# A change to a kernel

A Trainium2 kernel in raw Bass. Each change is traced through the code before it is run; then its result is given, and at the end why.

## The inputs

From the reference program:

~~~python
kernel_name = 'mk_decoder_preln_d2_seqx_r4_46f1f1'
~~~

The reference program's inputs, by name, type and shape:

~~~text
x: float32 [4, 512, 256]
ctx_1024: float32 [4, 1601, 256]
mask_BxSxS2_bk1: bool [4, 512, 1601]
L0_attn_W_qkv: float32 [256, 2048]
L0_attn_W_z: float32 [256, 1024]
L0_attn_W_b: float32 [256, 16]
L0_attn_W_a: float32 [256, 16]
L0_attn_dt_bias: float32 [16]
L0_attn_A_log: float32 [16]
L0_attn_conv_w: float32 [2048, 4]
L0_attn_norm_w: float32 [64]
L0_attn_W_out: float32 [1024, 256]
L0_xattn_Wq: float32 [256, 1024]
L0_xattn_bq: float32 [1024]
L0_xattn_Wk: float32 [256, 1024]
L0_xattn_bk: float32 [1024]
L0_xattn_Wv: float32 [256, 1024]
L0_xattn_bv: float32 [1024]
L0_xattn_Wo: float32 [1024, 256]
L0_xattn_bo: float32 [256]
L0_ffn_w1_w: float32 [1024, 256]
L0_ffn_w1_s: float32 [1024]
L0_ffn_w2_w: float32 [1024, 256]
L0_ffn_w2_s: float32 [1024]
L0_ffn_h1_w: float32 [1024, 1024]
L0_ffn_h1_s: float32 [1024]
L0_ffn_h2_w: float32 [1024, 1024]
L0_ffn_h2_s: float32 [1024]
L0_ffn_w3_w: float32 [256, 1024]
L0_ffn_w3_s: float32 [256]
L1_attn_ln1_g: float32 [256]
L1_attn_ln1_b: float32 [256]
L1_attn_W_in: float32 [256, 1024]
L1_attn_b_in: float32 [1024]
L1_attn_conv_w: float32 [512, 4]
L1_attn_conv_b: float32 [512]
L1_attn_W_xp: float32 [512, 48]
L1_attn_W_dt: float32 [16, 512]
L1_attn_b_dt: float32 [512]
L1_attn_A_log: float32 [512, 16]
L1_attn_D_skip: float32 [512]
L1_attn_W_out: float32 [512, 256]
L1_attn_b_out: float32 [256]
L1_attn_ln2_g: float32 [256]
L1_attn_ln2_b: float32 [256]
L1_attn_W_si: float32 [256, 256]
L1_attn_b_si: float32 [256]
L1_attn_gates: float32 [16, 3]
L1_attn_alpha: float32 [16]
L1_attn_W_so: float32 [256, 256]
L1_attn_b_so: float32 [256]
L1_xattn_W_q: float32 [256, 256]
L1_xattn_b_q: float32 [256]
L1_xattn_W_k: float32 [256, 256]
L1_xattn_b_k: float32 [256]
L1_xattn_W_v: float32 [256, 256]
L1_xattn_b_v: float32 [256]
L1_xattn_W_o: float32 [256, 256]
L1_xattn_b_o: float32 [256]
L1_ffn_router_w: float32 [8, 256]
L1_ffn_W1: float32 [8, 256, 1024]
L1_ffn_b1: float32 [8, 1024]
L1_ffn_W2: float32 [8, 1024, 256]
L1_ffn_b2: float32 [8, 256]
~~~

## The kernel

This version passes the check below. Parts that the changes do not touch are left out, as marked.

~~~python
from contextlib import ExitStack
import numpy as np
import concourse.bass as bass
from concourse import mybir
ALU = mybir.AluOpType
ACT = mybir.ActivationFunctionType
AX = mybir.AxisListType.X
F32 = mybir.dt.float32
F32R = mybir.dt.float32r
BF16 = mybir.dt.bfloat16
U8 = mybir.dt.uint8
I32 = mybir.dt.int32
P = 128
# ... lines 14 to 16 left out
TB = T // P
# ... lines 18 to 22 left out
class Scope:
# ... lines 24 to 32 left out
    def sb(self, name, shape, dt=F32):
        return self.stack.enter_context(self.nc.sbuf_tensor(f"{self.name}_{name}", shape, dt))
    def ps(self, name, shape, dt=F32):
        return self.stack.enter_context(self.nc.psum_tensor(f"{self.name}_{name}", shape, dt))
# ... lines 37 to 53 left out
def constants(nc, c):
    with Scope(nc, "const") as s:
# ... lines 56 to 59 left out
        def _(pool):
            nc.gpsimd.memset(c.ident[:], 0.0).then_inc(made, 1)
# ... lines 62 to 64 left out
            nc.gpsimd.affine_select(out=c.ident[:], in_=c.ident[:], compare_op=ALU.not_equal, fill=1.0,
# ... lines 66 to 70 left out
def layernorm(nc, c, name, src, dst, gain=None, shift=None, keep=None):
    GROUPS = NT // 4
    with Scope(nc, name) as s:
# ... lines 74 to 78 left out
        turned_ps = [s.ps(f"turned{k}", [P, DC, 512]) for k in range(2)]
# ... lines 80 to 83 left out
        turned = s.sem("turned")
# ... lines 85 to 89 left out
        def _(dve):
# ... lines 91 to 99 left out
            for g in range(GROUPS):
                if g >= 2 and keep is None:
                    dve.wait_ge(turned, g - 1)
# ... lines 103 to 107 left out
        def _(act):
            act.wait_ge(stats_ready, 1)
            nc.scalar.activation(std[:], mv[:, :, 1], ACT.Sqrt, bias=c.eps[:]).then_inc(std_ready, 1)
            for g in range(GROUPS):
                act.wait_ge(turned, g + 1)
                for d in range(DC):
                    last = nc.scalar.activation(dst[:, d, g * 512:(g + 1) * 512], turned_ps[g % 2][:, d, :], ACT.Identity,
# ... lines 115 to 118 left out
        def _(pe):
            for g in range(GROUPS):
# ... lines 121 to 123 left out
                for d in range(DC):
                    for t in range(4):
                        last = nc.tensor.transpose(turned_ps[g % 2][:, d, t * P:(t + 1) * P],
                                                   rows(4 * g + t)[:, d * P:(d + 1) * P], c.ident[:])
                last.then_inc(turned, 1)
HV, HK, DK = 16, 8, 64
CONV = 4
CT = 32
CP = 2 * CT
NU = T // CT
# ... lines 134 to 141 left out
def lay_gated_delta_net(a, rows, cols):
    p, f = np.arange(P)[:, None], np.arange(CT)[None, :]
    t, full = p % CT, np.arange(P)[None, :]
# ... lines 145 to 149 left out
    twice = np.arange(2 * CT)[None, :]
    f2, mine = twice % CT, p // CT % 2 == twice // CT
    levels = [mine & (t >> s + 1 == f2 >> s + 1) & (t >> s & 1 == 0) & (f2 >> s & 1 == 1) for s in range(LEVELS)]
    same = p // CT == full // CT
    marks = [*levels, mine, mine & (t == f2), t <= f, np.where(f < t, np.float32(NEG), np.float32(0.0)), p // CT == np.arange(B)[None, :],
# ... lines 155 to 168 left out
def gated_delta_net(nc, c):
    with Scope(nc, "gd") as s:
        k = Gates()
        k.rows = nc.dram_tensor("gd_rows", [B, T, ROW], F32).ap()
        marks = s.sb("marks", [P, LEVELS * CP + 2 * CP + 2 * CT + B + 2 * P])
# ... lines 174 to 179 left out
        k.mine, k.one, k.upto, k.never, k.batch, k.upto_all, k.same = mark(CP), mark(CP), mark(CT), mark(CT), mark(B), mark(P), mark(P)
        k.g, k.nG, k.eG, k.kob = (s.sb(n, [P, NU, HV]) for n in ("g", "nG", "eG", "kob"))
# ... lines 182 to 186 left out
def project_rows(nc, c, k):
    NS = B * NM
    NZT = TB * NZ
    with Scope(nc, "gp") as s:
# ... lines 191 to 257 left out
        turned = [s.ps(f"turned{n}", [P, TB, P]) for n in range(2)]
# ... lines 259 to 300 left out
        def _(act):
            def last_tap(i):
# ... lines 303 to 305 left out
                nc.scalar.activation(conv[:, i % 3, :], proj[i % 3][:], ACT.Copy, scale=convw[:, i % NM, CONV - 1:CONV]).then_inc(tap_ready, 1)
# ... lines 307 to 311 left out
            def turn_copy(i):
# ... lines 313 to 316 left out
                nc.scalar.activation(tile[:, gi % 4, :, m * P:(m + 1) * P], turned[i % 2][:], ACT.Copy).then_inc(tr_copied, 1)
# ... lines 318 to 370 left out
        def _(dve):
# ... lines 372 to 401 left out
            for i in range(NS):
# ... lines 403 to 418 left out
                if i == LOG_AT:
# ... lines 420 to 422 left out
                    nc.vector.scalar_tensor_tensor(out=k.nG[:], in0=soft[:, :, 0:HV], scalar=-1.0, in1=G_ps, op0=ALU.mult,
                                                   op1=ALU.subtract).then_inc(nG_ready, 1)
                    dve.wait_ge(nG_ready, 1)
                    nc.vector.tensor_tensor(kob_log[:], end_ps, k.nG[:], ALU.add).then_inc(nG_ready, 1)
# ... lines 427 to 431 left out
        def _(pe):
# ... lines 433 to 442 left out
            def turn_tile(i):
# ... lines 444 to 446 left out
                for t in range(TB):
                    last = nc.tensor.transpose(turned[i % 2][:, t, :], act_ct[:, i % 3, t * P:(t + 1) * P], c.ident[:])
# ... lines 449 to 460 left out
            def chunk_gates():
                pe.wait_ge(loaded, LOADS)
                for u in range(NU):
                    for d in range(DC):
                        for b in range(B):
                            tokens = c.xnT[:, d, b * T + u * CT:b * T + (u + 1) * CT]
                            last = nc.tensor.matmul(misc[b * CT:(b + 1) * CT, u * 2 * HV:(u + 1) * 2 * HV], tokens, wba[:, d, :],
# ... lines 468 to 475 left out
            def decays():
                pe.wait_ge(by_batch_ready, 2)
                pe.wait_ge(nG_ready, 2)
                for e in range(2):
                    last = nc.tensor.matmul(misc[e * DK:(e + 1) * DK, :], c.ones[:, 0:DK], by_batch[:, e].rearrange("p c b h -> p (c b h)"),
                                            start=True, stop=True)
                last.then_inc(dec_ready, 1)
            for i in range(NS):
                project(i)
                if i >= 3:
                    turn_tile(i - 3)
                if i % 2 == 1:
                    gate_tile(i // 2)
                if i == BA_AT:
                    chunk_gates()
                if i == SUM_AT:
                    sums()
                if i == DEC_AT:
                    decays()
            for i in range(NS - 3, NS):
                turn_tile(i)
def chunks(nc, c, k):
    HG = HV // 2
    OG = HV * DK // P
    q4 = [slice(b * CT, (b + 1) * CT) for b in range(B)]
    e2 = [slice(e * DK, (e + 1) * DK) for e in range(2)]
    pairs = [slice(w * CP, (w + 1) * CP) for w in range(2)]
    ITERATIONS = range(-1, NU + 3)
    with Scope(nc, "gd_c") as s:
        wout = s.sb("wout", [P, OG, D])
        norm_w = s.sb("norm_w", [P, 1])
# ... lines 507 to 514 stand in the diff
        PT = s.sb("PT", [P, 3, HV, CP])
        X = s.sb("X", [P, 2, HV, CP])
        XT = s.sb("XT", [P, HV, CP])
        XT0 = s.sb("XT0", [P, HV, CP])
        Y = s.sb("Y", [P, HV, CP])
        TT = s.sb("TT", [P, HV, CP])
        Bm = s.sb("Bm", [P, HV, DK])
        U = s.sb("U", [P, HV, DK])
        Uk = s.sb("Uk", [P, HV, DK])
        S = s.sb("S", [P, B * HG, DK])
        Sd = s.sb("Sd", [P, B * HG, DK])
        o = s.sb("o", [P, HV, DK])
        osq = s.sb("osq", [P, HV, DK])
        og = s.sb("og", [P, 2, HV, DK])
        ss = s.sb("ss", [P, 2, HV])
        std = s.sb("std", [P, 2, HV])
        rstd = s.sb("rstd", [P, 2, HV])
        oT = c.xnT[:].rearrange("p a (m t) -> p (a m) t", t=B * P).rearrange("p m (b t) -> p m b t", b=B)
        RING = 3
        ring = [s.ps(f"ring{n}", [P, 2, 512]) for n in range(RING)]
        lev = [s.ps(f"lev{n}", [P, HG, CP]) for n in range(2)]
# ... lines 536 to 540 left out
        ring_ready = s.sem("ring_ready")
        act_taken = s.sem("act_taken")
# ... lines 543 to 556 left out
        Ug_ready = s.sem("Ug_ready")
# ... lines 558 to 562 left out
        ss_ready = s.sem("ss_ready")
        std_ready = s.sem("std_ready")
        rstd_ready = s.sem("rstd_ready")
        og_ready = s.sem("og_ready")
        on_ready = s.sem("on_ready")
        block = s.block()
        LOADS = 2 * 16
        def unit(n):
            return 0 <= n < NU
        def outs_of(n):
            g = (n - 6) // 4
            return g if n % 4 == 2 and 0 <= g < NU // 4 else None
        turn, uses, nth, taken = {}, [], {}, {}
        ACT_TAKES = ("keys", "u", "E", "oT")
        def taker(use):
            return act_taken if use[0] in ACT_TAKES else dve_taken
        def take(*use):
            turn[use] = len(turn)
            uses.append(use)
            taken[taker(use)] = taken.get(taker(use), 0) + (B if use[0] == "E" else 1)
            nth[use] = taken[taker(use)]
# ... lines 584 to 598 stand in the diff
            if unit(n - 1):
                take("o", n - 1)
                take("s", n - 1, 0)
            if outs_of(n) is not None:
                take("out", outs_of(n), 2)
            if unit(n - 1):
                take("s", n - 1, 1)
            if outs_of(n) is not None:
                take("out", outs_of(n), 3)
            if unit(n - 2):
                take("oT", n - 2)
        def bank(*use):
            return ring[turn[use] % RING]
        def flat(*use):
            return bank(*use)[:].rearrange("p a n -> p (a n)")
        def by_heads(*use):
            return flat(*use).rearrange("p (h d) -> p h d", d=DK)
        def grams(u, which):
            w = bank("gram", u)[:].rearrange("p e (q w) -> p (e q) w", q=4)[:, :, which * CP:(which + 1) * CP]
            return w.unsqueeze(2).broadcast_to([P, HK, 2, CP])
        by_key = lambda w: w.rearrange("p (h r) t -> p h r t", r=2)
        by_batch = lambda w: w.rearrange("p h (b t) -> p h b t", b=2)
        per_head = lambda w, u, n: w[:, u, :].unsqueeze(2).broadcast_to([P, HV, n])
        each_head = lambda m, n: m.unsqueeze(1).broadcast_to([P, HV, n])
        columns = lambda w: w.rearrange("p h t -> p (h t)")
        def lev_count(n, level, what, g):
            return n * 4 * (LEVELS - 1) + (level - 1) * 4 + 2 * "YW".index(what) + g + 1
# ... lines 626 to 638 left out
        def _(sp):
            sp.dma_start(wout[:], c.dram["gd_wout"]).then_inc(loaded, 16)
            sp.dma_start(norm_w[:], c.dram["gd_norm"]).then_inc(loaded, 16)
            def load_qk(u):
                if u >= 3:
                    sp.wait_ge(ring_ready, turn["s", u - 3, 1] + 1)
                sp.dma_start(qk[:, u % 3], k.rows[:, u * CT:(u + 1) * CT, 0:VAT]).then_inc(qk_loaded[u % 3], 16)
            def load_vg(u):
                if u >= 2:
                    sp.wait_ge(Bm_ready, 2 * u - 2)
                    sp.wait_ge(og_ready, u - 1)
                sp.dma_start(vg[:, u % 2], k.rows[:, u * CT:(u + 1) * CT, VAT:ROW]).then_inc(vg_loaded[u % 2], 16)
            load_qk(0)
            load_qk(1)
            for u in range(NU):
                load_vg(u)
                if u + 2 < NU:
                    load_qk(u + 2)
        @block.gpsimd
        def _(pool):
            def decay_rows(u):
# ... lines 660 to 665 stand in the diff
                    pool.wait_ge(lev_ready, lev_count(u - 1, 1, "W", 1))
                    pool.wait_ge(X0_ready, u)
                even = odd_heads(XT0[:], 0)
                nc.gpsimd.tensor_tensor(even, odd_heads(N[:], 0), each_odd(k.levels[:, 0, :], 0), ALU.mult).then_inc(N0_ready, 1)
                pool.wait_ge(N0_ready, u + 1)
                nc.gpsimd.tensor_tensor(even, each_odd(k.one, 0), even, ALU.subtract).then_inc(XT0_ready, 1)
            def by_level(u, level):
                pool.wait_ge(N_ready, u + 1)
                if u:
                    pool.wait_ge(lev_ready, lev_count(u - 1, level, "Y", 1))
                nc.gpsimd.tensor_tensor(odd_heads(Ns[:, level - 1], level), odd_heads(N[:], level), each_odd(k.levels[:, level, :], level),
                                        ALU.mult).then_inc(Ns_ready, 1)
            def decayed_state(u):
                pool.wait_ge(S_ready, 1)
                if u:
                    pool.wait_ge(dve_taken, nth["s", u - 1, 1])
                nc.gpsimd.tensor_tensor(Sd[:], S[:], k.dec[:, u, :].unsqueeze(2).broadcast_to([P, B * HG, DK]), ALU.mult).then_inc(Sd_ready, 1)
            def gated(u):
                pool.wait_ge(dve_taken, nth["o", u])
                pool.wait_ge(vg_loaded[u % 2], u // 2 * 16 + 16)
                if u >= 2:
                    pool.wait_ge(ring_ready, turn["oT", u - 2] + 1)
                nc.gpsimd.tensor_tensor(og[:, u % 2], o[:], vg[:, u % 2, HV * DK:].rearrange("p (h d) -> p h d", d=DK), ALU.mult).then_inc(og_ready, 1)
            def normed(u):
                pool.wait_ge(rstd_ready, u + 1)
                pool.wait_ge(og_ready, u + 1)
                nc.gpsimd.tensor_tensor(og[:, u % 2], og[:, u % 2], per_head(rstd, u % 2, DK), ALU.mult).then_inc(on_ready, 1)
            nc.gpsimd.memset(eps[:], 1e-6).then_inc(eps_ready, 1)
            nc.gpsimd.memset(E[:], 0.0).then_inc(E_cleared, 1)
            decay_rows(0)
            nc.gpsimd.memset(S[:], 0.0).then_inc(S_ready, 1)
            nc.gpsimd.tensor_copy(XT0[:], each_head(k.one, CP)).then_inc(XT0_cleared, 1)
# ... lines 698 to 700 left out
            for n in ITERATIONS:
                if unit(n - 1):
                    decayed_state(n - 1)
                if unit(n - 2):
                    normed(n - 2)
                if unit(n):
                    by_level(n, 3)
                    by_level(n, 4)
                if unit(n + 1):
                    first_blocks(n + 1)
                    by_level(n + 1, 1)
                    by_level(n + 1, 2)
                if unit(n - 1):
                    gated(n - 1)
                if unit(n + 2):
                    decay_rows(n + 2)
        @block.scalar
        def _(act):
            def y_copy(n, level):
                for g in range(2):
                    act.wait_ge(lev_ready, lev_count(n, level, "Y", g))
# ... lines 722 to 728 stand in the diff
                    act.wait_ge(Uk_ready, u)
                nc.scalar.activation(columns(U[:]), flat("u", u), ACT.Copy).then_inc(act_taken, 1)
            def decays(u):
                act.wait_ge(ring_ready, turn["E", u] + 1)
                act.wait_ge(E_cleared, 1)
                if u:
                    act.wait_ge(dve_taken, nth["gram", u - 1])
                for b in range(B):
                    nc.scalar.activation(E[q4[b], :, b % 2 * CT:(b % 2 + 1) * CT], bank("E", u)[q4[b], 0, :].rearrange("p (h t) -> p h t", t=CT),
                                         ACT.Exp).then_inc(act_taken, 1)
            def square(u):
                act.wait_ge(dve_taken, nth["o", u])
                if u:
                    act.wait_ge(ss_ready, u)
                nc.scalar.activation(osq[:], o[:], ACT.Square).then_inc(osq_ready, 1)
            def deviations(u):
                act.wait_ge(ss_ready, u + 1)
                nc.scalar.activation(std[:, u % 2, :], ss[:, u % 2, :], ACT.Sqrt, bias=eps[:], scale=1.0 / DK).then_inc(std_ready, 1)
            def turned_rows(u):
                act.wait_ge(ring_ready, turn["oT", u] + 1)
                if u % 4 == 0 and u:
                    act.wait_ge(ring_ready, turn["out", u // 4 - 1, B - 1] + 1)
                nc.scalar.activation(oT[:, :, :, u % 4 * CT:(u % 4 + 1) * CT],
                                     flat("oT", u).rearrange("p (m b t) -> p m b t", m=OG, b=B), ACT.Copy).then_inc(act_taken, 1)
            act.wait_ge(eps_ready, 1)
            for n in ITERATIONS:
                if unit(n):
# ... lines 756 to 767 stand in the diff
                    square(n - 1)
                if unit(n):
                    y_copy(n, 4)
                if unit(n - 1):
                    deviations(n - 1)
                if unit(n - 2):
                    turned_rows(n - 2)
        @block.vector
        def _(dve):
            def update(n, level):
                for g in range(2):
                    mine = group[g]
                    dve.wait_ge(lev_ready, lev_count(n, level, "W", g))
                    nc.vector.tensor_tensor(X[:, n % 2, mine, :], X[:, n % 2, mine, :], lev[g][:], ALU.subtract).then_inc(X_ready, 1)
                    dve.wait_ge(X_ready, x_count(n, level, g))
                    nc.vector.transpose(columns(XT[:, mine, :]), columns(X[:, n % 2, mine, :])).then_inc(XT_ready, 1)
            def finish(n):
                if n:
                    dve.wait_ge(ring_ready, turn["u", n - 1] + 1)
                for g in range(2):
# ... lines 788 to 790 left out
            def right_sides(u):
                dve.wait_ge(ring_ready, turn["KS", u] + 1)
                if u:
                    dve.wait_ge(ring_ready, turn["u", u - 1] + 1)
                nc.vector.tensor_tensor(Bm[:], by_heads("KS", u), per_head(k.eG, u, DK), ALU.mult).then_inc(dve_taken, 1)
                dve.wait_ge(dve_taken, nth["KS", u])
# ... lines 797 to 801 left out
            def from_state(u):
                dve.wait_ge(ring_ready, turn["QS", u] + 1)
# ... lines 804 to 806 left out
                nc.vector.tensor_tensor(o[:], by_heads("QS", u), per_head(k.eG, u, DK), ALU.mult).then_inc(dve_taken, 1)
            def output(u):
                dve.wait_ge(ring_ready, turn["o", u] + 1)
                dve.wait_ge(dve_taken, nth["QS", u])
                nc.vector.tensor_tensor(o[:], by_heads("o", u), o[:], ALU.add).then_inc(dve_taken, 1)
            def decayed_solution(u):
                dve.wait_ge(act_taken, nth["u", u])
                if u:
                    dve.wait_ge(ring_ready, turn["s", u - 1, 1] + 1)
                nc.vector.tensor_tensor(Uk[:], U[:], per_head(k.kob, u, DK), ALU.mult).then_inc(Uk_ready, 1)
            def products(u):
                dve.wait_ge(ring_ready, turn["gram", u] + 1)
                dve.wait_ge(act_taken, nth["E", u])
# ... lines 820 to 822 left out
                nc.vector.tensor_tensor(by_key(N[:]), grams(u, 0), by_key(E[:]), ALU.mult).then_inc(N_ready, 1)
                nc.vector.tensor_tensor(by_key(PT[:, u % 3]), grams(u, 1), by_key(E[:]), ALU.mult).then_inc(dve_taken, 1)
# ... lines 825 to 837 left out
            def new_state(u, half):
# ... lines 839 to 842 left out
                nc.vector.tensor_tensor(columns(S[:, mine, :]), columns(Sd[:, mine, :]), flat("s", u, half), ALU.add).then_inc(dve_taken, 1)
# ... lines 844 to 886 left out
        def _(pe):
# ... lines 888 to 906 left out
                                                    start=True, stop=True)
                    last.then_inc(lev_ready, 1)
            def w_products(n, level):
                for g in range(2):
                    pe.wait_ge(Y_ready, y_count(n, level, g))
                    if level > 1:
                        pe.wait_ge(XT_ready, x_count(n, level - 1, g))
                    for j in range(HG):
                        h = g * HG + j
                        for rows in pairs:
                            y, x = Y[rows, h, :], (XT if level > 1 else XT0)[rows, h, :]
                            left, right = (x, y) if level < LEVELS - 1 else (y, x)
                            last = nc.tensor.matmul(lev[g][rows, j, :], left, right, start=True, stop=True)
                    last.then_inc(lev_ready, 1)
            def against_state(what, u):
                pe.wait_ge(S_ready, 1)
                if u:
                    pe.wait_ge(dve_taken, nth["s", u - 1, 1])
                pe.wait_ge(act_taken, nth["keys", u])
                await_bank(what, u)
                for q in range(4):
# ... lines 928 to 934 stand in the diff
                pe.wait_ge(qk_loaded[u % 3], u // 3 * 16 + 16)
                await_bank("keys", u)
                for a in range(8):
                    at = (HK * DK if a < 4 else 0) + a % 4 * P
                    last = nc.tensor.transpose(bank("keys", u)[:, a // 4, a % 4 * P:(a % 4 + 1) * P], qk[:, u % 3, at:at + P], c.ident[:])
                last.then_inc(ring_ready, 1)
            def solve(u):
                pe.wait_ge(TT_ready, 2 * u + 2)
                pe.wait_ge(Bm_ready, 2 * u + 2)
                await_bank("u", u)
                for j in range(HG):
                    for e in range(2):
                        h = e * HG + j
                        for rows in pairs:
# ... lines 949 to 967 stand in the diff
                last.then_inc(ring_ready, 1)
            def outputs(u):
                pe.wait_ge(act_taken, nth["u", u])
                pe.wait_ge(dve_taken, nth["gram", u])
                await_bank("o", u)
                for j in range(HG):
                    for e in range(2):
                        h = e * HG + j
                        for rows in pairs:
                            last = nc.tensor.matmul(bank("o", u)[rows, e, j * DK:(j + 1) * DK], PT[rows, u % 3, h, :], U[rows, h, :], start=True, stop=True)
                last.then_inc(ring_ready, 1)
            def new_state(u, half):
                if half == 0:
                    pe.wait_ge(Uk_ready, u + 1)
                await_bank("s", u, half)
                for q in range(4):
                    for e in range(2):
                        h, at = e * HG + 2 * q, HK * DK + (2 * q + e) * DK
                        for b in (2 * half, 2 * half + 1):
                            last = nc.tensor.matmul(bank("s", u, half)[e2[e], b % 2, q * P:(q + 1) * P], qk[q4[b], u % 3, at:at + DK],
                                                    Uk[q4[b], h:h + 2, :], start=True, stop=True)
                last.then_inc(ring_ready, 1)
            def turn_rows(u):
                pe.wait_ge(on_ready, u + 1)
                await_bank("oT", u)
                rows = og[:, u % 2].rearrange("p (m r) d -> p m (r d)", r=2)
                for m in range(OG):
                    last = nc.tensor.transpose(bank("oT", u)[:, m // 4, m % 4 * P:(m % 4 + 1) * P], rows[:, m, :], c.ident[:])
                last.then_inc(ring_ready, 1)
            def project_out(g, b):
                if g == 0:
                    pe.wait_ge(wout_ready, 1)
                pe.wait_ge(act_taken, nth["oT", 4 * g + 3])
                await_bank("out", g, b)
                for m in range(OG):
                    last = nc.tensor.matmul(bank("out", g, b)[:, 0, 0:D], oT[:, m, b, :], wout[:, m, :], start=(m == 0), stop=(m == OG - 1))
                last.then_inc(ring_ready, 1)
            for n in ITERATIONS:
                outs = outs_of(n)
                if unit(n - 1):
# ... lines 1008 to 1019 stand in the diff
                    y_products(n, 2)
                if unit(n - 1):
                    solve(n - 1)
# ... lines 1023 to 1029 stand in the diff
                if unit(n):
                    y_products(n, 3)
                if unit(n - 1):
                    outputs(n - 1)
                if unit(n):
                    w_products(n, 3)
                if unit(n - 1):
                    new_state(n - 1, 0)
                if outs is not None:
                    project_out(outs, 2)
                if unit(n):
                    y_products(n, 4)
                if unit(n - 1):
                    new_state(n - 1, 1)
                if outs is not None:
                    project_out(outs, 3)
                if unit(n):
                    w_products(n, 4)
                if unit(n - 2):
                    turn_rows(n - 2)
KEYS = [(n * 512, min(512, S2 - n * 512)) for n in range(-(-S2 // 512))]
# ... lines 1051 to 1067 left out
def masked_attention(nc, c):
# ... lines 1069 to 1077 left out
    PIECES = [("Q", 0)] + [("K", n) for n in range(len(KEYS))] + [("V", n) for n in range(-(-KT // 4))]
    FIRSTS = 1 + len(KEYS)
    TAKE_SHARE, TAKE_ATT = 3, 1
    with Scope(nc, "ma") as s:
# ... lines 1082 to 1089 left out
        K = s.sb("K", [P, 2, S2])
        Q = s.sb("Q", [P, 2, T])
# ... lines 1092 to 1111 left out
        ring_ready = s.sem("ring_ready")
        act_taken = s.sem("act_taken")
# ... lines 1114 to 1123 left out
        def keys(kt):
# ... lines 1125 to 1131 left out
        def pieces_of(u, slot):
# ... lines 1133 to 1135 left out
            return [places.index(slot) + (0 if u % 2 == 0 else FIRSTS)] if slot in places else []
# ... lines 1137 to 1142 left out
        taken = {act_taken: 0, dve_taken: 0}
        def taker(use):
            if use[0] == "T":
                return act_taken if use[2] in (0, 2, 4, 6, 12) else dve_taken
            return act_taken if use[0] in ("piece", "share") else dve_taken
        def take(*use):
            turn[use] = len(turn)
            uses.append(use)
            taken[taker(use)] += 1
            nth[use] = taken[taker(use)]
# ... lines 1153 to 1177 left out
        def _(sp):
            for dst, src in ((bias, "b"), (wo, "wo")):
                sp.dma_start(dst[:], c.dram[f"ma_{src}"]).then_inc(loaded, 16)
# ... lines 1181 to 1195 left out
        def _(pool):
# ... lines 1197 to 1201 left out
            def diagonals(u):
                pool.wait_ge(inv_ready, u + 1)
                if u:
                    pool.wait_ge(act_taken, nth["share", u - 1])
                for t in range(2):
                    for h in range(2):
                        last = nc.gpsimd.tensor_scalar(diag[:, t, h, :], c.ident[:], rtotal[:, t, h:h + 1], None, ALU.mult)
# ... lines 1209 to 1220 left out
        def _(act):
            def piece(q, n):
                what, m = PIECES[n]
                act.wait_ge(ring_ready, turn["piece", q, n] + 1)
                src = bank("piece", q, n)
                if what == "V":
                    n4, rows = len(range(4 * m, min(4 * m + 4, KT))), keys(4 * m)
                    ins = nc.scalar.activation(V[0:rows, q % 2, 4 * m:4 * m + n4, :],
                                               src[0:rows, 0:n4 * P].rearrange("p (k d) -> p k d", d=P), ACT.Copy)
                else:
                    k0, width = (0, T) if what == "Q" else KEYS[m]
                    dst = Q[:, q % 2, :] if what == "Q" else K[:, q % 2, k0:k0 + width]
                    ins = nc.scalar.activation(dst, src[:, 0:width], ACT.Identity, bias=bias[:, int(what == "K"), q % MP:q % MP + 1])
                ins.then_inc(act_taken, 1)
# ... lines 1235 to 1239 left out
            def turned(u, kt):
                n = keys(kt)
                act.wait_ge(ring_ready, turn["T", u, kt] + 1)
                nc.scalar.activation(PT[0:n, (u * KT + kt) % NPT, :, :], bank("T", u, kt)[0:n, :].rearrange("p (h q) -> p h q", h=2),
                                     ACT.Copy).then_inc(act_taken, 1)
            def shares(u):
# ... lines 1246 to 1248 left out
                nc.scalar.activation(share[:], bank("share", u)[:, 0:QH], ACT.Copy).then_inc(act_taken, 1)
# ... lines 1250 to 1255 left out
            for u in range(NW):
                for slot in range(SLOTS):
                    for kt in kts(slot):
                        if taker(("T", u, kt)) == act_taken:
                            turned(u, kt)
# ... lines 1261 to 1267 left out
        def _(dve):
# ... lines 1269 to 1274 left out
                nc.vector.tensor_tensor_reduce(prob[:, u % 2, t, h, k0:k0 + width], bank("S", u, t, n, h)[:, 0:width],
                                               mask[:, b % 2, half * 2 + t, k0:k0 + width], 1.0, -3.0e38, ALU.add, ALU.max,
                                               part[:, t, h, n:n + 1]).then_inc(dve_taken, 1)
# ... lines 1278 to 1282 left out
            def turned(u, kt):
                n = keys(kt)
# ... lines 1285 to 1290 left out
            def scale(u):
                b, p, half = UNITS[u]
                dve.wait_ge(pv_ready, u + 1)
                dve.wait_ge(act_taken, nth["share", u])
# ... lines 1295 to 1310 left out
            for u in range(NW):
                for slot in range(SLOTS):
                    for kt in kts(slot):
                        if taker(("T", u, kt)) == dve_taken:
                            turned(u, kt)
# ... lines 1316 to 1330 left out
        def _(pe):
# ... lines 1332 to 1336 left out
            def piece(q, n):
                what, m = PIECES[n]
# ... lines 1339 to 1344 left out
                dst = bank("piece", q, n)
                if what == "V":
                    for at, kt in enumerate(range(4 * m, min(4 * m + 4, KT))):
                        rows = keys(kt)
                        for k in range(DC):
                            last = nc.tensor.matmul(dst[0:rows, at * P:(at + 1) * P], ctxT[:, k, kt * P:kt * P + rows], w[:, q % 2, 2, k, :],
                                                    start=(k == 0), stop=(k == DC - 1))
                elif what == "Q":
                    for k in range(DC):
                        last = nc.tensor.matmul(dst[:], w[:, q % 2, 0, k, :], c.xnT[:, k, b * T:(b + 1) * T], start=(k == 0), stop=(k == DC - 1))
                else:
                    k0, width = KEYS[m]
                    for k in range(DC):
                        last = nc.tensor.matmul(dst[:, 0:width], w[:, q % 2, 1, k, :], ctxT[:, k, k0:k0 + width],
# ... lines 1359 to 1368 left out
                nc.tensor.matmul(bank("S", u, t, n, h)[:, 0:width], Q[rows, q % 2, q0:q0 + P], K[rows, q % 2, k0:k0 + width],
                                 start=True, stop=True).then_inc(ring_ready, 1)
            def turn_block(u, kt):
                n = keys(kt)
# ... lines 1373 to 1375 left out
                for h in range(2):
                    for t in range(2):
                        last = nc.tensor.transpose(bank("T", u, kt)[0:n, h * QH + t * P:h * QH + (t + 1) * P],
                                                   prob[:, u % 2, t, h, kt * P:kt * P + n], c.ident[:])
                last.then_inc(ring_ready, 1)
            def output(u, kt):
                q, n = pair(u), keys(kt)
# ... lines 1383 to 1468 left out
def full_attention(nc, c):
# ... lines 1470 to 1480 left out
    with Scope(nc, "fa") as s:
# ... lines 1482 to 1491 left out
        K = s.sb("K", [P, 2, FG, S2])
        Q = s.sb("Q", [P, 2, FG, T])
# ... lines 1494 to 1508 left out
        ring_ready = s.sem("ring_ready")
        ring_free = s.sem("ring_free")
        act_taken = s.sem("act_taken")
# ... lines 1512 to 1521 left out
        PIECES = [("Q", 0, 0)] + [("K", 0, n) for n in range(len(KEYS))] + [("V", 0, kt) for kt in range(KT)]
# ... lines 1523 to 1525 left out
        def keys(kt):
# ... lines 1527 to 1552 left out
        taken = {p_ready: 0, act_taken: 0, ring_free: 0}
        def taker(use):
            return p_ready if use[0] == "scores" else act_taken if use[:2] == ("piece", 0) else ring_free
        def take(*use):
            turn[use] = len(turn)
            uses.append(use)
            taken[taker(use)] += 1
            nth[use] = taken[taker(use)]
# ... lines 1561 to 1599 left out
        def _(sp):
            for dst, src in ((wq, "wq"), (wk, "wk"), (bqk, "bqk"), (wv, "wv"), (wo, "wo"), (sums, "sums"), (bv, "bv")):
                sp.dma_start(dst[:], c.dram[f"fa_{src}"]).then_inc(loaded, 16)
# ... lines 1603 to 1621 left out
        def _(act):
            def exps(u, kt):
                n = keys(kt)
# ... lines 1625 to 1628 left out
            def first_piece(n):
                what, g, m = PIECES[n]
                act.wait_ge(ring_ready, turn["piece", 0, n] + 1)
                src = bank("piece", 0, n)
                if what == "V":
                    rows = keys(m)
                    ins = nc.scalar.activation(V[0:rows, 0, m, :, 0:FD], src[0:rows, 0:D].rearrange("p (h d) -> p h d", d=FD), ACT.Copy)
                elif what == "Q":
# ... lines 1637 to 1640 left out
                ins.then_inc(act_taken, 1)
            def take_output(u):
# ... lines 1643 to 1645 left out
                nc.scalar.activation(raw[:], pv[:], ACT.Copy).then_inc(raw_ready, 1)
# ... lines 1647 to 1657 left out
        def _(dve):
# ... lines 1659 to 1675 left out
            def shift(u):
                b, g = UNITS[u]
                await_turn("less", u)
                if not b:
                    dve.wait_ge(act_taken, nth["piece", b, PIECES.index(("Q", g, 0))])
                nc.vector.tensor_tensor(Qm[:, u % 2, :], bank("less", u)[:], Q[:, b % 2, g, :], ALU.add).then_inc(ring_free, 1)
            def piece(b, n):
                what, g, m = PIECES[n]
                await_turn("piece", b, n)
                src = bank("piece", b, n)
                if what == "V":
                    rows = keys(m)
                    ins = nc.vector.tensor_copy(V[0:rows, b % 2, m, :, 0:FD], src[0:rows, 0:D].rearrange("p (h d) -> p h d", d=FD))
                elif what == "Q":
# ... lines 1690 to 1733 left out
        def _(pe):
# ... lines 1735 to 1739 left out
            def piece(b, n):
                what, g, m = PIECES[n]
# ... lines 1742 to 1744 left out
                dst = bank("piece", b, n)
                for k in range(DC):
                    if what == "V":
                        rows = keys(m)
                        last = nc.tensor.matmul(dst[0:rows, 0:D], ctxT[:, k, m * P:m * P + rows], wv[:, k, :],
                                                start=(k == 0), stop=(k == DC - 1))
                    elif what == "Q":
                        last = nc.tensor.matmul(dst[:], wq[:, k, g * P:(g + 1) * P], c.xnT[:, k, b * T:(b + 1) * T],
                                                start=(k == 0), stop=(k == DC - 1))
                    else:
                        k0, w = KEYS[m]
                        last = nc.tensor.matmul(dst[:, 0:w], wk[:, k, g * P:(g + 1) * P], ctxT[:, k, k0:k0 + w],
                                                start=(k == 0), stop=(k == DC - 1))
                last.then_inc(ring_ready, 1)
            def chunk(u, i):
# ... lines 1760 to 1762 left out
                if i == 0:
                    made_by("piece", b, PIECES.index(("K", g, len(KEYS) - 1)))
# ... lines 1765 to 1770 left out
            def turn_less(u):
                pe.wait_ge(less_ready, u + 1)
                await_bank("less", u)
                for t in range(TB):
                    last = nc.tensor.transpose(bank("less", u)[:, t * P:(t + 1) * P], less[:, t].rearrange("p j r -> p (j r)"),
                                               c.ident[:])
                last.then_inc(ring_ready, 1)
            def scores(u, kt, j):
                b, g = UNITS[u]
                n = keys(kt)
# ... lines 1781 to 1786 left out
            def output(u, kt):
                b, g = UNITS[u]
                n = keys(kt)
                if kt == 0 and g == 0:
                    made_by("piece", b, PIECES.index(("V", 0, KT - 1)))
# ... lines 1792 to 1868 left out
def ternary_mlp(nc, c):
# ... lines 1870 to 1872 left out
    with Scope(nc, "ffn") as s:
# ... lines 1874 to 1935 left out
        def _(pe):
            with pe.Fori(0, NB) as i:
                pe.wait_ge(loaded["w1"], 16)
                pe.wait_ge(loaded["w2"], 16)
                for m in range(MH):
                    if m >= 2:
                        pe.wait_ge(hid_ready, i * MH + (m - 1))
                    for dst, n in ((lin, "w2"), (up, "w1")):
                        for k in range(DC):
                            last = nc.tensor.matmul(dst[m % 2][:], w[n][:, k, m * P:(m + 1) * P], c.xnT[:, k, ds(i * 512, 512)],
# ... lines 1946 to 1978 left out
def lay_selective_scan(a, rows, cols):
# ... lines 1980 to 1986 left out
    per_head = lambda v: cols(np.repeat(v, D // v.shape[0]))
    return {
# ... lines 1989 to 1998 left out
        "wave_gates": np.stack([per_head(g("gates")[:, k]) for k in range(3)], 1),
        "wave_alpha": per_head(g("alpha")),
# ... lines 2001 to 2020 left out
def scan_channels(nc, c, xa):
    with Scope(nc, "scan") as s:
# ... lines 2023 to 2051 left out
        e2, gated = dBx[:, 0], dBx[:, 1]
# ... lines 2053 to 2103 left out
        def _(sp):
            for dst, src in ((win, "win"), (b_in, "bin"), (convw, "conv"), (conv_b, "conv_b"), (wxp, "wxp"), (wdt, "wdt"),
                             (b_dt, "bdt"), (neg_a, "A_log"), (skip, "skip"), (wout, "wout"), (pick, "pick")):
                sp.dma_start(dst[:], c.dram[f"scan_{src}"]).then_inc(loaded, 16)
# ... lines 2108 to 2135 left out
        def _(act):
            act.wait_ge(loaded, LOADS)
            nc.scalar.activation(neg_a[:], neg_a[:], ACT.Exp).then_inc(ready0, 1)
            with act.Fori(0, B) as b:
# ... lines 2140 to 2159 left out
                nc.scalar.activation(low_rank[:], B_ps[0:RANK, :], ACT.Copy).then_inc(rank_ready, 1)
                nc.scalar.activation(whole[:], B_ps[0:LOW + DBC, :], ACT.Copy).then_inc(whole_ready, 1)
# ... lines 2162 to 2169 left out
                nc.scalar.activation(dt[:], e2, ACT.Ln).then_inc(log_ready, 1)
                chain.close()
                def pick_rows(k, n, sync):
                    if sync is not None:
                        act.wait_ge(C_spread, sync + (1 + START))
                    nc.scalar.activation(picked[:, k], pick[:, ds(n, 1)].rearrange("p a e q -> p (a e) q"), ACT.Copy
                                         ).then_inc(pick_ready, 1)
                def spread_row(k, turn):
# ... lines 2178 to 2180 left out
                    nc.scalar.activation(Bs[:, k, :], B_ps[:], ACT.Copy).then_inc(B_ready, 1)
                def copy_C(n, turn):
# ... lines 2183 to 2186 left out
                    nc.scalar.activation(Cs[:, n % 2, :], C_ps[:], ACT.Copy).then_inc(Cs_ready, 1)
# ... lines 2188 to 2210 left out
        def _(dve):
# ... lines 2212 to 2216 left out
            with dve.Fori(0, B) as b:
# ... lines 2218 to 2240 left out
                nc.vector.tensor_scalar(e2, e1, 1.0, None, ALU.add).then_inc(w_ready, 1)
                dve.wait_ge(w_ready, b + 1)
                chain.link(nc.vector.scalar_tensor_tensor(out=e1, in0=e2, scalar=1.0, in1=e1, op0=ALU.subtract,
# ... lines 2244 to 2278 left out
        def _(pe):
# ... lines 2280 to 2283 left out
            with pe.Fori(0, B) as b:
# ... lines 2285 to 2301 left out
                def spread(e, k, turn):
                    dst, sem = ((B_ps, B_spread), (C_ps, C_spread))[e]
                    pe.wait_ge(pick_ready, turn + 1)
                    pe.sem_inc(passed, 1)
                    nc.tensor.matmul(dst[:], picked[:, k, e, :], parts[:], start=True, stop=True).then_inc(sem, 1)
                def add_up(k, first):
                    for m in range(CC):
                        last = nc.tensor.matmul(y_ps[m][:], c.ident[:], hC[:, k, m, :], start=first, stop=True,
# ... lines 2310 to 2348 left out
def waves(nc, c, xa):
    EDGE = 2
    with Scope(nc, "wave") as s:
# ... lines 2352 to 2383 left out
        def _(sp):
            for dst, src in ((wsi, "wsi"), (b_si, "bsi"), (gates, "gates"), (alpha, "alpha"), (wso, "wso")):
                sp.dma_start(dst[:], c.dram[f"wave_{src}"]).then_inc(loaded, 16)
# ... lines 2387 to 2408 left out
        def _(act):
            act.wait_ge(loaded, LOADS)
            with act.Fori(0, B) as b:
# ... lines 2412 to 2419 left out
                for to, edge in ((0, EDGE), (EDGE + T, EDGE + T - 1)):
                    last = nc.scalar.activation(up[:, :, to:to + EDGE], up[:, :, edge:edge + 1].broadcast_to([P, DC, EDGE]),
                                                ACT.Copy)
# ... lines 2423 to 2504 left out
def experts(nc, c):
# ... lines 2506 to 2508 left out
    with Scope(nc, "moe") as s:
# ... lines 2510 to 2514 left out
        before = s.sb("before", [P, P])
# ... lines 2516 to 2529 left out
        with Scope(nc, "moe_load") as first:
            block = first.block()
            @block.sync
            def _(sp):
                for dst, src in ((router, "router"), (order, "order"), (before, "before"), (token, "token"), (b1, "b1")):
                    sp.dma_start(dst[:], c.dram[f"moe_{src}"]).then_inc(small_loaded, 16)
# ... lines 2536 to 2573 left out
        turned = s.sem("turned")
# ... lines 2575 to 2658 left out
        def _(act):
# ... lines 2660 to 2665 left out
            def y0_copy(t):
# ... lines 2667 to 2669 left out
                nc.scalar.activation(y0[:, t // 4 % 2, t % 4, :], low[t % LOWS][:, 0:D], ACT.Copy).then_inc(y0_copied, 1)
            def rows_copy(g):
                act.wait_ge(turned, g + 1)
                for v in range(2):
                    nc.scalar.activation(row[:, v, g * 512:(g + 1) * 512], aux[v][:], ACT.Copy).then_inc(row_ready, 1)
            def own_copy(e):
                act.wait_ge(own_turned, e)
                for d in range(DC):
                    nc.scalar.activation(own[:, e % 2, d, :], aux[d][:, 0:CAPACITY], ACT.Copy).then_inc(own_ready, 1)
# ... lines 2679 to 2700 left out
        def _(dve):
            over = lambda v: v.unsqueeze(2).broadcast_to([P, NT, NE])
            softmax_chain = Chain(dve, softmax)
            def widen(g):
                if g >= 2:
                    dve.wait_ge(turned, g - 1)
# ... lines 2707 to 2782 left out
        def _(pe):
# ... lines 2784 to 2805 left out
            def turn_rows(g):
# ... lines 2807 to 2809 left out
                for v in range(2):
                    for t in range(4):
                        last = nc.tensor.transpose(aux[v][:, t * P:(t + 1) * P], wide[:, g % 2, v, t, :], c.ident[:])
                last.then_inc(turned, 1)
            def turn_own(e):
# ... lines 2815 to 2819 left out
                for d in range(DC):
                    for j in range(ST):
                        n = ROWS_OF[j]
                        last = nc.tensor.transpose(aux[d][:, j * P:j * P + n], taken[0:n, e - 1, j, d * P:(d + 1) * P], c.ident[0:n, 0:n])
# ... lines 2824 to 2866 left out
def program(nc, dram, layers=LAYERS):
    c = Core(dram)
    with ExitStack() as stack:
        c.x = stack.enter_context(nc.sbuf_tensor("x", [P, NT, D], F32))
        c.xnT = stack.enter_context(nc.sbuf_tensor("xnT", [P, DC, B * T], F32))
        c.ident = stack.enter_context(nc.sbuf_tensor("ident", [P, P], F32))
# ... lines 2873 to 2906 left out
~~~

## The check

Each version is built for the chip and then run in the instruction-level simulator with its race detector on. The run must end, and the outputs must be finite and agree with the reference within bounds. A version can fail by a data race, a semaphore race, a deadlock, NaN or inf, wrong values, a read of memory that it has not written, or a refusal by the build. The simulator fills memory that was never written with NaN and refuses most reads of bytes that still belong to an earlier tile.

## Change 1, to the kernel above

~~~diff
--- before.py
+++ after.py
@@ -507,8 +507,9 @@
         eps = s.sb("eps", [P, 1])
         qk = s.sb("qk", [P, 3, VAT])
         vg = s.sb("vg", [P, 2, ROW - VAT])
-        kqT = s.sb("kqT", [P, 2, 8, P])
+        kqT = s.sb("kqT", [P, 3, 8, P])
         Ug = s.sb("Ug", [P, HV, CT])
+        Un = s.sb("Un", [P, HV, CT])
         E = s.sb("E", [P, HV, CP])
         N = s.sb("N", [P, HV, CP])
         Ns = s.sb("Ns", [P, LEVELS - 1, HV, CP])
@@ -584,15 +585,16 @@
         for n in ITERATIONS:
             if unit(n - 1):
                 take("KS", n - 1)
-                take("QS", n - 1)
             if unit(n + 1):
                 take("keys", n + 1)
+                take("E", n + 1)
+            if unit(n - 1):
+                take("QS", n - 1)
             if outs_of(n) is not None:
                 take("out", outs_of(n), 0)
             if unit(n - 1):
                 take("u", n - 1)
             if unit(n + 1):
-                take("E", n + 1)
                 take("gram", n + 1)
             if outs_of(n) is not None:
                 take("out", outs_of(n), 1)
@@ -660,6 +662,7 @@
                 if u:
                     pool.wait_ge(ring_ready, turn["E", u - 1] + 1)
                 nc.gpsimd.tensor_tensor(Ug[:], each_head(k.upto, CT), per_head(k.g, u, CT), ALU.mult).then_inc(Ug_ready, 1)
+                nc.gpsimd.tensor_tensor(Un[:], each_head(k.never, CT), per_head(k.nG, u, CT), ALU.add).then_inc(Ug_ready, 1)
             def first_blocks(u):
                 pool.wait_ge(N_ready, u + 1)
                 if u:
@@ -722,7 +725,7 @@
                     nc.scalar.activation(Y[:, group[g], :], lev[g][:], ACT.Copy).then_inc(Y_ready, 1)
             def turned_keys(u):
                 act.wait_ge(ring_ready, turn["keys", u] + 1)
-                nc.scalar.activation(kqT[:, u % 2].rearrange("p a n -> p (a n)"), flat("keys", u), ACT.Copy).then_inc(act_taken, 1)
+                nc.scalar.activation(kqT[:, u % 3].rearrange("p a n -> p (a n)"), flat("keys", u), ACT.Copy).then_inc(act_taken, 1)
             def solved(u):
                 act.wait_ge(ring_ready, turn["u", u] + 1)
                 if u:
@@ -756,12 +759,11 @@
                     y_copy(n, 1)
                 if unit(n + 1):
                     turned_keys(n + 1)
+                    decays(n + 1)
                 if unit(n):
                     y_copy(n, 2)
                 if unit(n - 1):
                     solved(n - 1)
-                if unit(n + 1):
-                    decays(n + 1)
                 if unit(n):
                     y_copy(n, 3)
                 if unit(n - 1):
@@ -928,7 +930,7 @@
                     for b in range(B):
                         for e in range(2):
                             last = nc.tensor.matmul(bank(what, u)[q4[b], e, q * P:(q + 1) * P],
-                                                    kqT[e2[e], u % 2, q + 4 * ("KS", "QS").index(what), q4[b]],
+                                                    kqT[e2[e], u % 3, q + 4 * ("KS", "QS").index(what), q4[b]],
                                                     S[e2[e], b * HG + 2 * q:b * HG + 2 * q + 2, :], start=True, stop=True)
                 last.then_inc(ring_ready, 1)
             def turn_keys(u):
@@ -949,19 +951,18 @@
                             last = nc.tensor.matmul(bank("u", u)[rows, e, j * DK:(j + 1) * DK], TT[rows, h, :], Bm[rows, h, :], start=True, stop=True)
                 last.then_inc(ring_ready, 1)
             def log_decays(u):
-                pe.wait_ge(Ug_ready, u + 1)
+                pe.wait_ge(Ug_ready, 2 * u + 2)
                 await_bank("E", u)
                 dst = bank("E", u)[:, 0, :].rearrange("p (h t) -> p h t", t=CT)
                 nc.tensor.matmul(dst, k.same, Ug[:], start=True, stop=False)
-                nc.tensor.matmul(dst, c.ident[:], per_head(k.nG, u, CT), start=False, stop=False)
-                nc.tensor.matmul(dst, c.ident[:], each_head(k.never, CT), start=False, stop=True).then_inc(ring_ready, 1)
+                nc.tensor.matmul(dst, c.ident[:], Un[:], start=False, stop=True).then_inc(ring_ready, 1)
             def gram(u):
                 pe.wait_ge(act_taken, nth["keys", u])
                 await_bank("gram", u)
                 for q in range(4):
                     for rows in pairs:
                         for e in range(2):
-                            turned = kqT[e2[e], u % 2].rearrange("p (w q) t -> p w q t", w=2)
+                            turned = kqT[e2[e], u % 3].rearrange("p (w q) t -> p w q t", w=2)
                             last = nc.tensor.matmul(
                                 bank("gram", u)[rows, e, q * P:(q + 1) * P].rearrange("p (w t) -> p w t", w=2),
                                 turned[:, 0, q, rows], turned[:, :, q, rows], start=True, stop=True)
@@ -1008,12 +1009,13 @@
                     against_state("KS", n - 1)
                 if unit(n):
                     y_products(n, 1)
+                if unit(n + 1):
+                    turn_keys(n + 1)
+                    log_decays(n + 1)
+                if unit(n):
+                    w_products(n, 1)
                 if unit(n - 1):
                     against_state("QS", n - 1)
-                if unit(n):
-                    w_products(n, 1)
-                if unit(n + 1):
-                    turn_keys(n + 1)
                 if outs is not None:
                     project_out(outs, 0)
                 if unit(n):
@@ -1023,7 +1025,6 @@
                 if unit(n):
                     w_products(n, 2)
                 if unit(n + 1):
-                    log_decays(n + 1)
                     gram(n + 1)
                 if outs is not None:
                     project_out(outs, 1)
~~~

### Trace

1. The hunks, in order.
   - Allocations: `kqT` goes from 2 to 3 slots and `Un` [P, HV, CT] is new.
   - `take` order: `keys` and `E` of n+1 move ahead of `QS` of n-1, which alters `turn`, `nth` and ring slots.
   - Pool `decay_rows`: a second instruction writes `Un` and increments `Ug_ready`.
   - ACT `turned_keys`: slot `u % 3`.
   - ACT order: `decays(n + 1)` moves to just after `turned_keys(n + 1)`.
   - PE `against_state`: slot `u % 3`.
   - PE `log_decays`: waits for `2 * u + 2`, and two matmuls become one with `Un`.
   - PE `gram`: slot `u % 3`.
   - PE order: `turn_keys`, `log_decays`, `w_products(n, 1)`, `against_state("QS")`; the old `log_decays` place is removed.

2. Space. `kqT` grows by 8·128·4 = 4096 bytes and `Un` adds 16·32·4 = 2048. The `oT` view fixes `DC` = 2 if T = 512, so NU = 16, VAT = 1024 and ROW = 3072. The `gd_c` tiles then come to about 160128 bytes. `x`, `xnT`, the constants, `marks`, the four gate tiles and `dec` add about 43000. gives Some outer allocations are left out, so the sum is not complete, but no printed line exceeds the space.

3. Does PE issue order equal `take` order? This matters because `ring_ready` is one counter. For a middle n the takes are KS(n-1), keys(n+1), E(n+1), QS(n-1), out0, u(n-1), gram(n+1), out1, o, s0, out2, s1, out3, oT(n-2). PE issues KS, `y_products(n, 1)`, `turn_keys`, `log_decays`, `w_products(n, 1)`, QS, out0, y2, `solve`, w2, `gram`, out1, then the unchanged tail. The ring users come in the same order, so `turn[...] + 1` names the right increment.

4. Do the taker counters match? ACT's takes are keys (1), E (B = 4), u (1), oT (1). ACT issues `turned_keys`, `decays` (four increments), `solved`, `turned_rows`. Same order. For n = -1: keys(0) gives 1, E(0) gives 5. For n = 0: keys(1) gives 6, E(1) gives 10. On DVE the takes stay KS, QS, out0, gram, out1, o, s0, out2, s1, out3 as before; only ACT uses moved between them. The counts agree.

5. Who still reads a `kqT` slot when it is rewritten? `turned_keys(n + 1)` writes slot (n+1)%3, last used for unit n-2. Readers of n-2 are `gram(n-2)`, KS(n-2) and QS(n-2), the last in PE iteration n-1. ACT waits for `turn["keys", n + 1] + 1`, which counts PE increments issued after QS(n-2); matmuls complete in program order by the Trainium skill's TensorE page. With two slots QS(n-1) would now conflict, since it follows keys(n+1); with three, n-1 and n+1 differ (u = 3: slots 0 and 2 for units 3 and 5). All printed `kqT` accesses use `% 3`.

6. Can the new `Un` be read early or overwritten early? Pool writes `Ug` then `Un`, each incrementing `Ug_ready`. Unit 0 brings it to 2, unit 1 to 4, unit 15 to 32. PE waits for 2, 4, 32: every increment so far, so neither can be missing. The next `decay_rows(u)` first waits for `turn["E", u - 1] + 1`, and that increment sits on the last matmul, the reader of `Un`; the earlier reader of `Ug` completed before it. One wait covers both writes.

7. Operands of the Pool instruction. `each_head(k.never, CT)` is [P, 16, 32] and `per_head(k.nG, u, CT)` is [P, 16, 32]; all are SBUF float32, and no PSUM is touched. `k.nG` is written by DVE in `project_rows`, an earlier scope with its own block, as is `k.g`, which Pool already reads. `never` and `upto` are both slices of the same `marks` tile.

8. Value of E. Before, PSUM held same·Ug + nG + never. Now it is same·Ug + (nG + never), the identity passing `Un` through with `start=False` after a `start=True` matmul over the same output. Where `never` is 0 the sum is nG exactly; where it is NEG both forms are hugely negative, and only the rounding order changes. `stop=True` moves to the new last matmul, which carries `ring_ready`.

9. Does the earlier `decays(n + 1)` overwrite `E` while DVE reads unit n? It waits for `nth["gram", n]`, incremented by the PT product, the second read of `E` in the printed lines, after `N`. DVE takes gram(n) in iteration n-1, before KS(n-1). No wait here points forward. Lines 825 to 837 are left out.

10. Deadlock through the ring, three uses back.
    - keys(n+1) needs s1(n-2) or out3, both DVE of iteration n-1. E needs oT(n-3), ACT's last work of iteration n-1.
    - QS needs KS taken, and for that take `right_sides(n-1)` needs only KS and u(n-2). If DVE puts `update(n, 1)` first, its `w_products(n, 1)` is issued before QS.
    - u needs keys or, with out0, E: both come on ACT before `y_copy(n, 2)` and `solved`. gram needs E or QS, and old E already needed QS at that place. out1 needs out0, which old gram already needed.
    - o needs QS or u; both are served earlier.

    The cycle question closes.

11. Deadlock through Pool and ACT. `log_decays(n + 1)` needs `decay_rows(n + 1)`, the end of Pool iteration n-1. Before it come `by_level(n, 2)`, `first_blocks(n)` and `gated(n-2)`, whose waits on PE and DVE reach no later than iteration n-1; `gated(n-2)` also waits for its `vg` load. ACT does `y_copy(n, 1)` before `turned_keys`, so `w_products(n, 1)` gets its Y although two ACT tasks follow. `qk(n+1)` loads after s1(n-2), also iteration n-1.

12. Ends of the loop. At n = -1 only keys(0), E(0), gram(0) exist, turns 0 to 2. At n = 0 turn 3 needs keys(0), turn 4 needs E(0), turn 5 needs gram(0). From n = NU-1 keys and E vanish and the order KS, QS, u is that of before.

13. Weighing. The riskiest new access is the rewrite of a `kqT` slot ahead of QS of the unit two back; the third slot with the `turn["keys", u] + 1` wait closes it. The second is `Un`, closed by `pe.wait_ge(Ug_ready, 2 * u + 2)` and the existing `E` wait on Pool. No printed line fails, and the forecast is a pass, with left-out allocations and DVE order as residual risk.

Verdict before the run: it passes the check (chance of passing: 89 in 100).

### Result

The version passed the check. It also gave the right result on a Trainium2 chip.

## Why change 1 passed

A near version failed with a data race:

~~~text
RaceCondition: Single-core race (core 0)
READ(gd_c_kqT) without proper synchronization with prior op WRITE(gd_c_kqT) which is Activation instruction #277, but this READ is only synchronized with Activation instructions through #276.
Prior Instruction I-2908 : ACT Activation wait:S[gd_c_ring_ready]>=8 out=[dt.float32@gd_c_kqT_set:[[2048, 128], [1, 1024]]] in=[dt.float32@gd_c_ring1_set:[[1024, 128], [1, 1024]], 0, 1, 0] func=ActivationFunctionType.Copy  update:S[gd_c_act_taken]++1
[cut]
~~~

From that version to this one:

~~~diff
--- before.py
+++ after.py
@@ -508,5 +508,5 @@
         qk = s.sb("qk", [P, 3, VAT])
         vg = s.sb("vg", [P, 2, ROW - VAT])
-        kqT = s.sb("kqT", [P, 2, 8, P])
+        kqT = s.sb("kqT", [P, 3, 8, P])
         Ug = s.sb("Ug", [P, HV, CT])
         Un = s.sb("Un", [P, HV, CT])
@@ -726,5 +726,5 @@
             def turned_keys(u):
                 act.wait_ge(ring_ready, turn["keys", u] + 1)
-                nc.scalar.activation(kqT[:, u % 2].rearrange("p a n -> p (a n)"), flat("keys", u), ACT.Copy).then_inc(act_taken, 1)
+                nc.scalar.activation(kqT[:, u % 3].rearrange("p a n -> p (a n)"), flat("keys", u), ACT.Copy).then_inc(act_taken, 1)
             def solved(u):
                 act.wait_ge(ring_ready, turn["u", u] + 1)
@@ -931,5 +931,5 @@
                         for e in range(2):
                             last = nc.tensor.matmul(bank(what, u)[q4[b], e, q * P:(q + 1) * P],
-                                                    kqT[e2[e], u % 2, q + 4 * ("KS", "QS").index(what), q4[b]],
+                                                    kqT[e2[e], u % 3, q + 4 * ("KS", "QS").index(what), q4[b]],
                                                     S[e2[e], b * HG + 2 * q:b * HG + 2 * q + 2, :], start=True, stop=True)
                 last.then_inc(ring_ready, 1)
@@ -963,5 +963,5 @@
                     for rows in pairs:
                         for e in range(2):
-                            turned = kqT[e2[e], u % 2].rearrange("p (w q) t -> p w q t", w=2)
+                            turned = kqT[e2[e], u % 3].rearrange("p (w q) t -> p w q t", w=2)
                             last = nc.tensor.matmul(
                                 bank("gram", u)[rows, e, q * P:(q + 1) * P].rearrange("p (w t) -> p w t", w=2),
~~~

The change puts `turn_keys(n + 1)` and `log_decays(n + 1)` ahead of `against_state("QS", n - 1)` on PE. The danger is `kqT`: ACT's `turned_keys(n + 1)` may now overwrite a slot before QS of unit n-1 has read it.

With `kqT[:, u % 3]` units n-1 and n+1 use different slots. The slot rewritten was unit n-2's, whose last reader, QS(n-2), is a PE iteration earlier. `act.wait_ge(ring_ready, turn["keys", u] + 1)` covers that reader, since the Trainium skill's TensorE page says that matmuls complete in program order.

The near version has `u % 2`, so n-1 and n+1 share a slot. The message's writer waits for `gd_c_ring_ready` >= 8 and reads `ring1`. Counting the new `take` order, keys(2) has turn 7: it waits for 8 and 7 % 3 = 1. It writes slot 0, where QS(0), turn 9, still has to read unit 0. QS(0) is the likely reader; the message does not name it. Its synchronisation through ACT #276 fits the last `y_copy(1, 1)`, which `w_products(1, 1)` has awaited on PE just before.

The deciding rule comes from the code: a slot may be rewritten only after its last reader, and the wait on `ring_ready` covers only the readers that PE's order places before the awaited increment.

The trace in hindsight. The forecast was right. Step 5 decided it: it names the two-slot conflict that the near version then showed, and closes it with the third slot and the `turn["keys", n + 1] + 1` wait.

One false detail stands in step 10: "old E already needed QS at that place" holds only without `out0`. With it, old E came three uses after keys, and old gram needed `out0`. The conclusion survives, as DVE takes QS before `out0`.

Step 10 also rested on the left-out DVE order, step 2 on left-out allocations and step 9 on the left-out lines holding no further read of `E`. The pass settles these for the check, and the correct chip result settles the space and the deadlock doubts there.

To carry over. When a producer of a rotating buffer is issued earlier than a reader of an older unit, recount how many units are live at the rewrite and check that every write and read of that buffer uses the new slot count.
